# A change to a kernel

A Trainium2 kernel in raw Bass. Each change is traced through the code before it is run; then its result is given, and at the end why.

## The inputs

From the reference program:

~~~python
kernel_name = 'mk_decoder_preln_d1_seqx_r8_9339b6'
~~~

The reference program's inputs, by name, type and shape:

~~~text
x: float32 [16, 256, 128]
ctx_768: float32 [16, 1601, 96]
L0_attn_w_q: float32 [128, 128]
L0_attn_b_q: float32 [128]
L0_attn_w_k: float32 [128, 128]
L0_attn_b_k: float32 [128]
L0_attn_w_v: float32 [128, 128]
L0_attn_b_v: float32 [128]
L0_attn_w_out: float32 [128, 128]
L0_attn_b_out: float32 [128]
L0_xattn_Wq: float32 [128, 1024]
L0_xattn_Wk: float32 [96, 1024]
L0_xattn_Wv: float32 [96, 1024]
L0_xattn_Wo: float32 [1024, 128]
L0_xattn_bo: float32 [128]
L0_ffn_attention_mask: float32 [4, 1, 512, 512]
L0_ffn_position_ids: int32 [4, 512]
L0_ffn_router_w: float32 [128, 1]
L0_ffn_router_b: float32 [1]
L0_ffn_wq: float32 [128, 128]
L0_ffn_wk: float32 [128, 128]
L0_ffn_wv: float32 [128, 128]
L0_ffn_wo: float32 [128, 128]
L0_ffn_w1: float32 [128, 512]
L0_ffn_w2: float32 [512, 128]
L0_ffn_ln1: float32 [128]
L0_ffn_ln2: float32 [128]
~~~

## The kernel

This version passes the check below. Parts that the changes do not touch are left out, as marked.

~~~python
from contextlib import ExitStack
import numpy as np
import concourse.bass as bass
from concourse import mybir
F32 = mybir.dt.float32
BF16 = mybir.dt.bfloat16
I32 = mybir.dt.int32
ALU = mybir.AluOpType
ACT = mybir.ActivationFunctionType
AX_X = mybir.AxisListType.X
P = 128
B, S, D = 16, 256, 128
T = S // P
NC, DC = 1601, 96
H, DH = 16, 64
KT = 13
KP = -(-NC // KT)
KFULL = NC - (KP - 1) * KT
HP = H // 2
W2 = 2 * S
TILES = HP * KT
# ... lines 22 to 27 left out
LN_EPS, RMS_EPS = 1e-5, 1e-6
ROPE_BASE = 10000.0
PRING = 8
AV_LAG = 4
# ... lines 32 to 34 left out
class Engine:
    def __init__(self, eng, sem):
        self.eng, self.sem, self.n, self.seen = eng, sem, 0, {}
    def did(self, ins):
        self.n += 1
        ins.then_inc(self.sem, 1)
        return Mark(self.sem, self.n)
    def wait(self, *marks):
        for m in marks:
            if m is not None and self.seen.get(id(m.sem), 0) < m.value:
                self.eng.wait_ge(m.sem, m.value)
                self.seen[id(m.sem)] = m.value
# ... lines 47 to 53 left out
def build(nc, a, out):
    with ExitStack() as ctx:
        regions = [ctx.enter_context(ExitStack())]
        def sb(name, shape, dt=F32):
            return regions[-1].enter_context(nc.sbuf_tensor(name, shape, dt))
        def sem(name):
            return ctx.enter_context(nc.semaphore(name))
        PE = Engine(nc.tensor, sem("pe_steps"))
        AC = Engine(nc.scalar, sem("act_steps"))
        VE = Engine(nc.vector, sem("dve_steps"))
        PO = Engine(nc.gpsimd, sem("pool_steps"))
# ... lines 65 to 67 left out
        def load(key, dst, src, eng=sp):
            if key not in arrival:
                arrival[key] = Arrival(sem("in_" + key))
            return arrival[key].of(eng.dma_start(dst, src))
        PS = ctx.enter_context(nc.psum_tensor("PS", [P, 8, 512], F32))
        ident = sb("ident", [P, P])
# ... lines 74 to 81 left out
        wqT = sb("wqT", [P, P])
        wkT = sb("wkT", [P, P])
        wv = sb("wv", [P, P])
        woutT = sb("woutT", [P, P])
        wvo = sb("wvo", [P, P])
        cols = sb("cols", [P, 3])
        brow = sb("brow", [P, P])
        xbo = sb("xbo", [P, P])
        crow = sb("crow", [P, P])
        big = {n: (n, [P, HP, D if n in ("xWqT", "xWo") else DC]) for n in ("xWqT", "xWkT", "xWvT", "xWo")}
# ... lines 92 to 96 left out
        ln1r = sb("ln1r", [P, P])
        ln2r = sb("ln2r", [P, P])
        rwr = sb("rwr", [P, P])
        rbc = sb("rbc", [P, 1])
        posi = sb("posi", [P, MB, T], I32)
        msk = sb("msk", [P, MB, T, S])
        X = sb("X", [P, B * T, D])
        X3 = sb("X3", [P, B * T, D + 2])
# ... lines 105 to 115 stand in the diff
                    w_in = load("w", cols[:, i:i + 1], a[n].rearrange("(p o) -> p o", o=1), act)
                for n, t in (("b_out", brow), ("xbo", xbo), ("ln1", ln1r), ("ln2", ln2r)):
# ... lines 118 to 135 stand in the diff
        Cl = [sb(f"Cl{i}", [KP, KT, DC], BF16) for i in range(2)]
        ChT = [sb(f"ChT{i}", [DC + 2, KT, KP], BF16) for i in range(2)]
# ... lines 138 to 163 stand in the diff
            sp_wait = (c_split.get(b - 1),)
            SP.wait(*sp_wait)
            load("ctx", Cf[0:KP - 1, :, :], c[b, 0:last, :].rearrange("(p t) d -> p t d", t=KT))
            load("ctx", Cf[KP - 1:KP, 0:KFULL, :],
                 c[b, last:NC, :].rearrange("(o t) d -> o t d", o=1))
            return load("ctx", Cf[KP - 1:KP, KFULL:KT, :],
                        c[b, NC - (KT - KFULL):NC, :].rearrange("(o t) d -> o t d", o=1))
        c_split = {}
        ctx_in = {0: load_context(0)}
        for n, t in (("wq", fwq[:, 0, :]), ("wk", fwq[:, 1, :]), ("wv", fwv[:, :]), ("wo", fwo[:, :]),
                     ("w1", fw1[:, :]), ("w2", fw2[:, :, :])):
            src = a["f" + n]
            fw_in = load("fw", t, src.rearrange("(j p) n -> p j n", p=P) if n == "w2" else src)
        fw_in = load("fw", posi[:, :, :], a["position_ids"][:, 0:S].rearrange("b (p t) -> p b t", t=T))
        for mb in range(MB):
            fw_in = load("fw", msk[:, mb, :, :],
                         a["attention_mask"][mb, 0, 0:S, 0:S].rearrange("(p t) n -> p t n", t=T))
        def const(ins):
            m = PO.did(ins)
            PO.wait(m)
            return m
        const(pool.memset(ident[:, :], 0.0))
        const(pool.memset(identb[:, :], 0.0))
        const(pool.memset(lower[:, :, :, :], 1.0))
        m0 = const(pool.memset(headmask[:, :], 1.0))
        m0 = const(pool.memset(blockmask[:, :], 1.0))
        PO.wait(m0)
        for t in (ident, identb):
            ident_ready = const(pool.affine_select(out=t[:, :], in_=t[:, :], compare_op=ALU.not_equal, fill=1.0,
                                                    base=0, pattern=[[-1, P]], channel_multiplier=1))
        consts = const(pool.memset(minus_half[:, :], -0.5))
        for i in range(FD // 2):
            inv = float(np.float32(1.0) / np.power(np.float32(ROPE_BASE), np.float32(2 * i / FD)))
            const(pool.memset(inv_freq[:, i:i + 1], inv))
        for t in range(T):
            const(pool.affine_select(out=lower[:, t, :, :], in_=lower[:, t, :, :], compare_op=ALU.is_gt, fill=0.0,
                                      base=t, pattern=[[-1, T], [-T, P]], channel_multiplier=T))
        m1 = const(pool.affine_select(out=headmask[:, :], in_=headmask[:, :], compare_op=ALU.is_ge, fill=0.0,
                                       base=0, pattern=[[-FD, FH]], channel_multiplier=1))
        m2 = const(pool.affine_select(out=blockmask[:, :].rearrange("p (h d) -> p h d", d=FD),
# ... lines 204 to 206 left out
        PO.wait(m1, m2)
        const(pool.affine_select(out=headmask[:, :], in_=headmask[:, :], compare_op=ALU.is_ge, fill=0.0,
                                  base=FD - 1, pattern=[[FD, FH]], channel_multiplier=-1))
        const(pool.affine_select(out=blockmask[:, :].rearrange("p (h d) -> p h d", d=FD),
                                  in_=blockmask[:, :].rearrange("p (h d) -> p h d", d=FD),
                                  compare_op=ALU.is_ge, fill=0.0,
                                  base=31, pattern=[[32, 4], [0, FD]], channel_multiplier=-1))
        m3 = const(pool.iota(sloti[:, :], pattern=[[1, CAP]], base=0, channel_multiplier=0))
        PO.wait(m3)
        m4 = const(pool.tensor_copy(slots[:, :], sloti[:, :]))
        PO.wait(m4)
        const(pool.memset(slots[:, NSEL:CAP], -1.0))
# ... lines 219 to 227 stand in the diff
            PO.wait(m)
            return PO.did(pool.tensor_tensor(dst, dst, minus_half[:, 0:n], ALU.pow))
        PE.wait(w_in, ident_ready)
        pe.matmul(PS[:, 0, 0:P], wv[:, :], woutT[:, :], start=True, stop=True)
        made = PE.did(pe.matmul(PS[:, 1, 0:P], cols[:, 2:3].to_broadcast([P, P]), woutT[:, :], start=True, stop=True))
        VE.wait(made, w_in)
# ... lines 234 to 241 stand in the diff
                r = slice(DH * even, DH * even + DH)
                for j in range(4):
                    c = j * P
                    pe.matmul(PS[:, banks[even], c:c + DC], big["xWqT"][r, 4 * q + j, :], big["xWkT"][r, 4 * q + j, :],
                              start=True, stop=True)
                    mm = pe.matmul(PS[0:DC, banks[2 + even], c:c + D], big["xWvT"][r, 4 * q + j, :],
                                   big["xWo"][r, 4 * q + j, :], start=True, stop=True)
            made = PE.did(mm)
            AC.wait(made)
            VE.wait(made, consts)
# ... lines 252 to 389 stand in the diff
        PH = PF[:, :, :].bitcast(BF16).rearrange("p r (n w) -> p r n w", w=2)[:, :, :, 1]
# ... lines 391 to 402 stand in the diff
        x_marks = {}
        def split_context(b):
            i = b % 2
            PO.wait(ctx_in[b], av_used.get(b - 2), c_tr.get(b - 2))
            m = PO.did(pool.tensor_copy(Ch[i][:, :, 0:DC], Cf[:, :, :]))
            PO.wait(m)
            c_split[b] = PO.did(pool.tensor_tensor(Cl[i][:, :, :], Cf[:, :, :], Ch[i][:, :, 0:DC], ALU.subtract))
        c_tr, c_ready = {}, {}
        def transpose_context(b, part, t0, t1):
            i = b % 2
            src, dst = (Ch, ChT) if part == 0 else (Cl, ClT)
            bank = PS[0:DC, 7, :].bitcast(BF16)
            PE.wait(c_split[b], small_free[0], ident_ready)
            for t in range(t0, t1):
                m = pe.transpose(bank[:, (t - t0) * KP:(t - t0 + 1) * KP], src[i][:, t, 0:DC], identb[0:KP, 0:KP])
            c_tr[b] = PE.did(m)
            AC.wait(c_tr[b], st_used.get(b - 2), consts)
            m = AC.did(act.activation(dst[i][0:DC, t0:t1, :],
                                      bank[:, 0:(t1 - t0) * KP].rearrange("p (t k) -> p t k", k=KP), ACT.Copy))
            small_free[0] = c_ready[b] = m
# ... lines 423 to 431 stand in the diff
            hi = AC.did(act.activation(AH[i][0:DC, cols_], PS[0:DC, 7, :], ACT.Copy))
            VE.wait(hi)
            m = VE.did(dve.tensor_tensor(AL[i][:, cols_], PS[0:DC, 7, :], AH[i][0:DC, cols_], ALU.subtract))
# ... lines 435 to 441 stand in the diff
                m = pe.matmul(PS[:, MAXB[k] + n, 0:NKEY], AH[i][0:DC, ht * P:(ht + 1) * P], keys[:, c:c + NKEY],
                              start=True, stop=True)
            m = PE.did(m)
            max_used[b] = m
# ... lines 446 to 473 stand in the diff
            m = PE.did(pe.matmul(o, ClT[i][:, t, :], AH[i][0:DC, cols_], start=False, stop=True))
            st_used[b] = m
            AC.wait(m, av_done.get(n - PRING))
            exp_done[n] = st_free[k] = AC.did(act.activation(PF[:, r, :], o, ACT.Exp))
            if n % 2:
                VE.wait(exp_done[n], av_done.get(n - PRING))
                lo_done[n] = lo_done[n - 1] = VE.did(dve.tensor_tensor(
                    PL[:, r - 1:r + 1, :], PF[:, r - 1:r + 1, :], PH[:, r - 1:r + 1, :], ALU.subtract))
        def values_tile(n):
            b, hp, t = n // TILES, n % TILES // KT, n % KT
            i, r = b % 2, n % PRING
            rows = KP if t < KFULL else KP - 1
            PE.wait(exp_done[n], c_split[b])
            if t == 0:
                PE.wait(acc_free[0])
            c_hi, c_lo = Ch[i][0:rows, t, :], Cl[i][0:rows, t, :]
            pe.matmul(PS[0:DC + 1, 6, :], c_hi, PH[0:rows, r, :], start=(t == 0), stop=False)
            pe.matmul(PS[0:DC, 6, :], c_lo, PH[0:rows, r, :], start=False, stop=False)
            PE.wait(lo_done[n])
            m = PE.did(pe.matmul(PS[0:DC + 1, 6, :], c_hi, PL[0:rows, r, :], start=False, stop=(t == KT - 1)))
            av_done[n] = av_used[b] = m
# ... lines 495 to 523 stand in the diff
                                                    scale=1.0, scalar=0.0, op0=ALU.mult, op1=ALU.add,
# ... lines 525 to 536 stand in the diff
            VE.wait(sel_steps["row"], consts)
            for t in range(T):
                w = X3[:, T * b + t, D:D + 1]
                for j, op in enumerate((ALU.is_gt, ALU.is_ge)):
                    VE.did(dve.tensor_scalar(junk[:, 2 * t + j, :], row, w, None, op, ALU.add,
                                             accum_out=cnt[:, i, j, t:t + 1]))
                m = VE.did(dve.scalar_tensor_tensor(out=junk[:, 4 + t, :], in0=row, scalar=w,
                                                    in1=lower[:, t, :, :].rearrange("p u q -> p (u q)"),
                                                    op0=ALU.is_equal, op1=ALU.mult, accum_out=cnt[:, i, 2, t:t + 1]))
            small_free[0] = m
            VE.wait(m)
            VE.did(dve.tensor_tensor(rank[:, i, :], cnt[:, i, 0, :], cnt[:, i, 2, :], ALU.add))
            m = VE.did(dve.tensor_scalar(keep[:, i, :], cnt[:, i, 1, :], NSEL + 0.5, None, ALU.is_gt))
            VE.wait(m)
            for t in range(T):
                VE.did(dve.tensor_scalar(GT[:, T * b + t, :], slots[:, :], rank[:, i, t:t + 1], None, ALU.is_equal))
                m = VE.did(dve.scalar_tensor_tensor(out=X[:, T * b + t, :], in0=X3[:, T * b + t, 0:D],
# ... lines 554 to 577 stand in the diff
                split_context(b + 1)
# ... lines 579 to 605 stand in the diff
        for gq in range(NG):
            for b4 in range(4):
                for t in range(T):
                    tt = (4 * gq + b4) * T + t
                    r = slice(32 * b4, 32 * b4 + 32)
                    pe.matmul(PS[r, gq, 0:D + 2], GT[:, tt, :], X3[:, tt, :], start=(t == 0), stop=(t == T - 1))
                for t in range(T):
                    tt = (4 * gq + b4) * T + t
                    r = slice(32 * b4, 32 * b4 + 32)
                    m = pe.matmul(PS[r, 4 + gq, 0:S], GT[:, tt, :], msk[:, min(4 * gq + b4, MB - 1), t, :],
# ... lines 616 to 618 left out
            xs_ready = VE.did(dve.tensor_copy(XS[:, gq, :], PS[:, gq, 0:D + 2]))
            AC.wait(gathered)
            if gq == 0:
                mrow = sb("mrow", [P, NG, S])
            mrow_ready = AC.did(act.activation(mrow[:, gq, :], PS[:, 4 + gq, 0:S], ACT.Copy))
        ss = sb("ss", [P, 2, NG])
        hn = sb("hn", [P, NG, D])
        sq = sb("sq", [P, NG, D])
        def rmsnorm_rows(x_of, gain, which, after):
            VE.wait(after)
            for k in range(NG):
                m = VE.did(dve.tensor_tensor_reduce(out=sq[:, k, :], in0=x_of(k), in1=x_of(k), scale=1.0, scalar=0.0,
                                                    op0=ALU.mult, op1=ALU.add, accum_out=ss[:, which, k:k + 1]))
            r = rsqrt(ss[:, which, :], ss[:, which, :], NG, 1.0 / D, RMS_EPS, m)
            VE.wait(r)
            for k in range(NG):
                m = VE.did(dve.scalar_tensor_tensor(out=hn[:, k, :], in0=x_of(k), scalar=ss[:, which, k:k + 1],
                                                    in1=gain[:, :], op0=ALU.mult, op1=ALU.mult))
            return m
        def transpose_rows(dst, src_of, bank, after):
            PE.wait(*after)
            for k in range(NG):
                m = pe.transpose(PS[:, bank, k * P:(k + 1) * P], src_of(k), ident[:, :])
            m = PE.did(m)
            AC.wait(m)
# ... lines 644 to 653 left out
        VE.wait(xs_ready, consts)
# ... lines 655 to 661 left out
        for part in TURN:
# ... lines 663 to 674 left out
        AC.wait(m)
# ... lines 676 to 703 left out
        AC.wait(m)
# ... lines 705 to 709 left out
        AC.wait(hnT_ready)
# ... lines 711 to 729 left out
        PO.wait(qk_ready, trig_ready)
# ... lines 731 to 757 left out
        for gq in range(NG):
            for b4 in range(4):
                b = 4 * gq + b4
                VE.wait(fkT_ready, kx_used.get(b - 4))
# ... lines 762 to 780 left out
            AC.wait(m)
# ... lines 782 to 790 left out
        for gq in range(NG):
# ... lines 792 to 795 left out
            AC.wait(m)
# ... lines 797 to 824 left out
        PO.wait(sel_steps[B - 1])
# ... lines 826 to 840 left out
        for f in range(F // P):
            m = PE.did(pe.matmul(PS[:, tbank[f], :], fw1[:, f * P:(f + 1) * P], hn2T[:, :], start=True, stop=True))
            AC.wait(m)
# ... lines 844 to 858 left out
        for g2 in range(2):
# ... lines 860 to 873 left out
            last = stored.of(sp.dma_start(out_dram[:, 8 * g2:8 * g2 + 8, :, :], X4[:, 8 * g2:8 * g2 + 8, :, :]))
        SP.wait(last)
# ... lines 876 to 902 left out
~~~

## The check

Each version is built for the chip and then run in the instruction-level simulator with its race detector on. The run must end, and the outputs must be finite and agree with the reference within bounds. A version can fail by a data race, a semaphore race, a deadlock, NaN or inf, wrong values, a read of memory that it has not written, or a refusal by the build. The simulator fills memory that was never written with NaN and refuses most reads of bytes that still belong to an earlier tile.

## Change 1, to the kernel above

~~~diff
--- before.py
+++ after.py
@@ -105,11 +105,10 @@
         GT = sb("GT", [P, B * T, CAP])
         x_dram = a["x"].rearrange("b (p t) d -> p b t d", t=T)
         X4 = X[:, :, :].rearrange("p (b t) d -> p b t d", t=T)
-        NPAIR = B // 2
         x_in = []
-        for pr in range(NPAIR):
-            x_in.append(load(f"x{pr}", X4[:, 2 * pr:2 * pr + 2, :, :], x_dram[:, 2 * pr:2 * pr + 2, :, :]))
-            if pr == 0:
+        for b in range(B):
+            x_in.append(load(f"x{b}", X4[:, b, :, :], x_dram[:, b, :, :]))
+            if b == 0:
                 for n, t in (("w_qT", wqT), ("w_kT", wkT), ("w_v", wv), ("w_outT", woutT)):
                     w_in = load("w", t[:, :], a[n], act)
                 for i, n in enumerate(("b_q", "b_k", "b_v")):
@@ -118,18 +117,18 @@
                     w_in = load("w", t[:, :], a[n].rearrange("(o n) -> o n", o=1).to_broadcast([P, P]), act)
                 w_in = load("w", rwr[:, :], a["router_w"].rearrange("n o -> o n").to_broadcast([P, P]), act)
                 w_in = load("w", rbc[:, :], a["router_b"].rearrange("(o n) -> o n", o=1).to_broadcast([P, 1]), act)
-        stats = sb("stats", [P, 4, 6])
-        mv = sb("mv", [P, 2, 4, 2])
-        rstd = sb("rstd", [P, 2, 4])
+        stats = sb("stats", [P, 3, T, 6])
+        mv = sb("mv", [P, 3, T, 2])
+        rstd = sb("rstd", [P, 3, T])
         junk = sb("junk", [P, 8, S], BF16)
         cnt = sb("cnt", [P, 2, 3, T])
         wraw = sb("wraw", [P, 2, T])
         keep = sb("keep", [P, 2, T])
         rank = sb("rank", [P, 2, T])
         regions.append(ctx.enter_context(ExitStack()))
-        X2T = sb("X2T", [P, B, S])
-        G = sb("G", [P, H, DC])
-        M = sb("M", [DC + 1, H, D + 1])
+        X2T = sb("X2T", [P, 2, B, S], BF16)
+        G = sb("G", [P, 2, H, DC], BF16)
+        M = sb("M", [DC + 1, 2, H, D + 1], BF16)
         rxa = sb("rxa", [P, 2, T])
         Cf = sb("Cf", [KP, KT, DC])
         Ch = [sb(f"Ch{i}", [KP, KT, DC + 1], BF16) for i in range(2)]
@@ -138,26 +137,26 @@
         ClT = [sb(f"ClT{i}", [DC, KT, KP], BF16) for i in range(2)]
         AH = [sb(f"AH{i}", [DC + 2, H * S], BF16) for i in range(2)]
         AL = [sb(f"AL{i}", [DC, H * S], BF16) for i in range(2)]
-        U = [sb(f"U{i}", [DC + 1, W2]) for i in range(2)]
+        U = [sb(f"U{i}", [DC + 1, 2, W2], BF16) for i in range(2)]
         pmax = sb("pmax", [P, 2, H * T, 2])
         nmax = sb("nmax", [P, 2, H * T])
         mh = sb("mh", [H * T, P], BF16)
         ml = sb("ml", [H * T, P], BF16)
+        xn = sb("xn", [P, T, D])
+        xT = sb("xT", [P, S])
+        qT = sb("qT", [P, S])
+        kT = sb("kT", [P, S])
+        vp = sb("vp", [P, T, D])
+        nm = sb("nm", [P, T])
+        den = sb("den", [P, T])
+        rden = sb("rden", [P, T])
+        ex = sb("ex", [P, T, S])
+        exT = sb("exT", [P, T, T, P])
+        xn2 = sb("xn2", [P, T, D])
         regions.append(ctx.enter_context(ExitStack()))
         big = {n: sb(*v) for n, v in big.items()}
         for n in big:
             big_in = load("xw", big[n][:, :, :], a[n].rearrange("(j p) n -> p j n", p=P), act)
-        xn = sb("xn", [P, 2, 4, D])
-        xT = sb("xT", [P, 2, W2])
-        qT = sb("qT", [P, 2, W2])
-        kT = sb("kT", [P, 2, W2])
-        vp = sb("vp", [P, 2, 4, D])
-        nm = sb("nm", [P, 2, 4])
-        den = sb("den", [P, 2, 4])
-        rden = sb("rden", [P, 2, 4])
-        ex = sb("ex", [P, 2, T, S])
-        exT = sb("exT", [P, 2, T, T, P])
-        xn2 = sb("xn2", [P, 2, 4, D])
         def load_context(b):
             c = a["ctx_768"]
             last = (KP - 1) * KT
@@ -219,9 +218,8 @@
         for i in range(2):
             const(pool.memset(ChT[i][DC:DC + 2, :, :], 1.0))
             const(pool.memset(Ch[i][:, :, DC:DC + 1], 1.0))
-        m5 = const(pool.memset(M[:, :, :], 0.0))
-        PO.wait(m5)
-        consts = const(pool.memset(M[DC:DC + 1, :, D:D + 1], 1.0))
+        const(pool.memset(M[:, :, :, :], 0.0))
+        consts = const(pool.memset(M[DC:DC + 1, 0, :, D:D + 1], 1.0))
         def rsqrt(dst, var, n, scale, eps, after):
             PO.wait(after)
             m = PO.did(pool.tensor_scalar(dst, var, scale, eps, ALU.mult, ALU.add))
@@ -234,8 +232,8 @@
         VE.did(dve.tensor_copy(wvo[:, :], PS[:, 0, 0:P]))
         wvo_ready = VE.did(dve.tensor_tensor(crow[:, :], PS[:, 1, 0:P], brow[:, :], ALU.add))
         PE.wait(big_in, wvo_ready)
-        G2 = G[:, :, :].rearrange("p (j e) c -> p e j c", e=2)
-        M2 = M[:, :, :].rearrange("p (j e) c -> p e j c", e=2)
+        G2 = G[:, :, :, :].rearrange("p w (j e) c -> p w e j c", e=2)
+        M2 = M[:, :, :, :].rearrange("p w (j e) c -> p w e j c", e=2)
         for q in range(2):
             banks = ((2, 3, 4, 5), (6, 7, 0, 1))[q]
             for even in range(2):
@@ -252,138 +250,121 @@
             for even in range(2):
                 g4 = PS[:, banks[even], :].rearrange("p (h c) -> p h c", c=P)[:, :, 0:DC]
                 m4_ = PS[0:DC, banks[2 + even], :].rearrange("p (h c) -> p h c", c=P)
-                g_done = AC.did(act.activation(G2[:, even, 4 * q:4 * q + 4, :], g4, ACT.Copy, scale=DH ** -0.5))
-                m_done = VE.did(dve.tensor_copy(M2[0:DC, even, 4 * q:4 * q + 4, 0:D], m4_))
-        weights_done = (g_done, m_done)
-        ln_turn = [0]
+                js = slice(4 * q, 4 * q + 4)
+                g_hi = AC.did(act.activation(G2[:, 0, even, js, :], g4, ACT.Copy, scale=DH ** -0.5))
+                m_hi = AC.did(act.activation(M2[0:DC, 0, even, js, 0:D], m4_, ACT.Copy))
+                VE.wait(g_hi, m_hi)
+                VE.did(dve.scalar_tensor_tensor(out=G2[:, 1, even, js, :], in0=g4, scalar=DH ** -0.5,
+                                                in1=G2[:, 0, even, js, :], op0=ALU.mult, op1=ALU.subtract))
+                weights_done = VE.did(dve.tensor_tensor(M2[0:DC, 1, even, js, 0:D], m4_,
+                                                        M2[0:DC, 0, even, js, 0:D], ALU.subtract))
         ln_last = {}
-        def layernorm(x_of, dst_of, n, after):
-            i = ln_turn[0] % 2
-            ln_turn[0] += 1
-            VE.wait(*after)
-            VE.wait(ln_last.get("stats"), ln_last.get(i))
-            for k in range(n):
-                m = VE.did(dve.bn_stats(stats[:, k, :], x_of(k)))
-            VE.wait(m)
-            for k in range(n):
-                m = VE.did(dve.bn_aggr(mv[:, i, k, :], stats[:, k, :]))
-            ln_last["stats"] = m
-            r = rsqrt(rstd[:, i, 0:n], mv[:, i, 0:n, 1], n, 1.0, LN_EPS, m)
-            VE.wait(r)
-            for k in range(n):
-                m = VE.did(dve.tensor_scalar(dst_of(k), x_of(k), mv[:, i, k, 0:1], rstd[:, i, k:k + 1],
-                                             ALU.subtract, ALU.mult))
-            ln_last[i] = m
+        def norm_stats(which, b, x_mark):
+            VE.wait(x_mark, ln_last.get(which))
+            for t in range(T):
+                m = VE.did(dve.bn_stats(stats[:, which, t, :], X[:, T * b + t, :]))
+            VE.wait(m)
+            for t in range(T):
+                m = VE.did(dve.bn_aggr(mv[:, which, t, :], stats[:, which, t, :]))
+            ln_last["rstd", which] = rsqrt(rstd[:, which, :], mv[:, which, :, 1], T, 1.0, LN_EPS, m)
+        def norm_apply(which, b, dst_of, dst_free=None):
+            VE.wait(ln_last["rstd", which], dst_free)
+            for t in range(T):
+                m = VE.did(dve.tensor_scalar(dst_of(t), X[:, T * b + t, :], mv[:, which, t, 0:1],
+                                             rstd[:, which, t:t + 1], ALU.subtract, ALU.mult))
+            ln_last[which] = m
             return m
-        st = [dict() for _ in range(NPAIR + 6)]
+        small_free = [weights_done]
         SA_SCALE = float(D) ** -0.5
-        def g(p, k):
-            return st[p].get(k) if p >= 0 else None
-        def sa_norm(p):
-            i = p % 2
-            st[p]["xn"] = layernorm(lambda k: X[:, 4 * p + k, :], lambda k: xn[:, i, k, :], 4,
-                                    (x_in[p], g(p - 2, "xT_made")))
-        def sa_project(p):
-            i = p % 2
-            PE.wait(st[p]["xn"], ident_ready, *weights_done, g(p - 1, "xT"), g(p - 1, "x2T_ev"))
-            for k in range(4):
-                m = pe.transpose(PS[:, 0, k * P:(k + 1) * P], xn[:, i, k, :], ident[:, :])
-            st[p]["xT_made"] = PE.did(m)
-            AC.wait(st[p]["xT_made"], g(p - 2, "v_made"))
-            st[p]["xT"] = AC.did(act.activation(xT[:, i, :], PS[:, 0, :], ACT.Copy))
-            PE.wait(st[p]["xT"], w_in, wvo_ready,
-                    g(p - 1, "q"), g(p - 1, "k"), g(p - 1, "v"))
-            q_made = PE.did(pe.matmul(PS[:, 1, :], wqT[:, :], xT[:, i, :], start=True, stop=True))
-            k_made = PE.did(pe.matmul(PS[:, 2, :], wkT[:, :], xT[:, i, :], start=True, stop=True))
-            for k in range(4):
-                m = pe.matmul(PS[:, 3, k * P:(k + 1) * P], xT[:, i, k * P:(k + 1) * P], wvo[:, :], start=True, stop=True)
-            st[p]["v_made"] = PE.did(m)
-            AC.wait(q_made, g(p - 2, "s_made"))
-            st[p]["q"] = AC.did(act.activation(qT[:, i, :], PS[:, 1, :], ACT.Identity, bias=cols[:, 0:1]))
-            VE.wait(k_made, g(p - 2, "s_made"))
-            st[p]["k"] = VE.did(dve.tensor_scalar(kT[:, i, :], PS[:, 2, :], cols[:, 1:2], None, ALU.add))
-            VE.wait(st[p]["v_made"], g(p - 2, "o_made"))
-            st[p]["v"] = VE.did(dve.tensor_copy(vp[:, i, :, :], PS[:, 3, :].rearrange("p (k d) -> p k d", d=D)))
-        def sa_scores(p):
-            i = p % 2
-            PE.wait(st[p]["q"], st[p]["k"])
-            for j in range(2):
-                PE.wait(g(p - 1, f"ex{j}"))
+        sa = {}
+        bo_added, x2T_ready = {}, {}
+        def sa_transpose(b):
+            PE.wait(sa["xn"], ident_ready, small_free[0])
+            for t in range(T):
+                m = pe.transpose(PS[:, 7, t * P:(t + 1) * P], xn[:, t, :], ident[:, :])
+            sa["xn_read"] = PE.did(m)
+            AC.wait(sa["xn_read"], sa.get("xT_read"))
+            small_free[0] = sa["xT"] = AC.did(act.activation(xT[:, :], PS[:, 7, 0:S], ACT.Copy))
+        def sa_query_key(b):
+            PE.wait(sa["xT"], w_in, small_free[0])
+            pe.matmul(PS[:, 7, 0:S], wqT[:, :], xT[:, :], start=True, stop=True)
+            m = PE.did(pe.matmul(PS[:, 7, S:2 * S], wkT[:, :], xT[:, :], start=True, stop=True))
+            VE.wait(m, sa.get("scores"))
+            q = VE.did(dve.tensor_scalar(qT[:, :], PS[:, 7, 0:S], cols[:, 0:1], SA_SCALE, ALU.add, ALU.mult))
+            AC.wait(m, q, sa.get("scores"))
+            small_free[0] = sa["qk"] = AC.did(act.activation(kT[:, :], PS[:, 7, S:2 * S], ACT.Identity,
+                                                             bias=cols[:, 1:2]))
+        def sa_value(b):
+            PE.wait(wvo_ready, small_free[0])
+            for t in range(T):
+                m = pe.matmul(PS[:, 7, t * P:(t + 1) * P], xT[:, t * P:(t + 1) * P], wvo[:, :], start=True, stop=True)
+            sa["xT_read"] = PE.did(m)
+            AC.wait(sa["xT_read"], sa.get("out"))
+            small_free[0] = sa["v"] = AC.did(act.activation(vp[:, :, :], PS[:, 7, 0:T * D].rearrange(
+                "p (t d) -> p t d", d=D), ACT.Copy))
+        def sa_scores(b):
+            PE.wait(sa["qk"], small_free[0])
+            for t in range(T):
+                m = pe.matmul(PS[:, 7, t * S:(t + 1) * S], qT[:, t * P:(t + 1) * P], kT[:, :], start=True, stop=True)
+            sa["scores"] = PE.did(m)
+            VE.wait(sa["scores"], sa.get("ex"))
+            m = VE.did(dve.tensor_reduce(nm[:, :], PS[:, 7, :].rearrange("p (t n) -> p t n", n=S), AX_X, ALU.max,
+                                         negate=True))
+            AC.wait(m, sa.get("ex_read"), sa.get("x1"))
+            for t in range(T):
+                m = AC.did(act.activation(ex[:, t, :], PS[:, 7, t * S:(t + 1) * S], ACT.Exp,
+                                          bias=nm[:, t:t + 1], accum_out=den[:, t:t + 1]))
+            small_free[0] = sa["ex"] = m
+        def sa_turn(b):
+            PE.wait(sa["ex"], small_free[0])
+            for kt in range(T):
                 for t in range(T):
-                    c = j * S + t * P
-                    m = pe.matmul(PS[:, 4 + j, t * S:(t + 1) * S], qT[:, i, c:c + P], kT[:, i, j * S:(j + 1) * S],
-                                  start=True, stop=True)
-                st[p]["s_made"] = PE.did(m)
-                VE.wait(st[p]["s_made"], g(p - 2, f"ex{j}"))
-                m = VE.did(dve.tensor_reduce(nm[:, i, 2 * j:2 * j + 2],
-                                             PS[:, 4 + j, :].rearrange("p (t n) -> p t n", n=S), AX_X, ALU.max,
-                                             negate=True))
-                PO.wait(m)
-                m = PO.did(pool.tensor_scalar(nm[:, i, 2 * j:2 * j + 2], nm[:, i, 2 * j:2 * j + 2], SA_SCALE, 0.0,
-                                              ALU.mult, ALU.add))
-                AC.wait(m, g(p - 1, f"exT_made{j}"), g(p - 2, "x1"))
-                for t in range(T):
-                    k = 2 * j + t
-                    m = AC.did(act.activation(ex[:, j, t, :], PS[:, 4 + j, t * S:(t + 1) * S], ACT.Exp,
-                                              bias=nm[:, i, k:k + 1], scale=SA_SCALE, accum_out=den[:, i, k:k + 1]))
-                st[p][f"ex{j}"] = m
-        def sa_output(p):
-            i = p % 2
-            for j in range(2):
-                PE.wait(st[p][f"ex{j}"], g(p - 1 if j == 0 else p, "exT"))
+                    c = (kt * T + t) * P
+                    m = pe.transpose(PS[:, 7, c:c + P], ex[:, t, kt * P:(kt + 1) * P], ident[:, :])
+            sa["ex_read"] = PE.did(m)
+            AC.wait(sa["ex_read"], sa.get("out"))
+            small_free[0] = sa["exT"] = AC.did(act.activation(
+                exT[:, :, :, :], PS[:, 7, :].rearrange("p (k t q) -> p k t q", k=T, t=T), ACT.Copy))
+            PO.wait(sa["xn"], wvo_ready)
+            for t in range(T):
+                m = PO.did(pool.tensor_tensor(X[:, T * b + t, :], X[:, T * b + t, :], crow[:, :], ALU.add))
+            sa["x+c"] = m
+        def sa_output(b):
+            PE.wait(sa["exT"], sa["v"], small_free[0])
+            for t in range(T):
                 for kt in range(T):
-                    for t in range(T):
-                        c = (kt * T + t) * P
-                        m = pe.transpose(PS[:, 6, c:c + P], ex[:, j, t, kt * P:(kt + 1) * P], ident[:, :])
-                st[p][f"exT_made{j}"] = PE.did(m)
-                AC.wait(st[p][f"exT_made{j}"], g(p - 1, "o_made"))
-                st[p]["exT"] = AC.did(act.activation(exT[:, j, :, :, :],
-                                                     PS[:, 6, :].rearrange("p (k t q) -> p k t q", k=T, t=T), ACT.Copy))
-                PE.wait(st[p]["exT"], st[p]["v"], g(p - 1, "x1"))
-                for t in range(T):
-                    for kt in range(T):
-                        m = pe.matmul(PS[:, 7, (2 * j + t) * P:(2 * j + t + 1) * P], exT[:, j, kt, t, :],
-                                      vp[:, i, 2 * j + kt, :], start=(kt == 0), stop=(kt == T - 1))
-                st[p]["o_made"] = PE.did(m)
-            PO.wait(st[p]["xn"], wvo_ready)
-            for k in range(4):
-                m = PO.did(pool.tensor_tensor(X[:, 4 * p + k, :], X[:, 4 * p + k, :], crow[:, :], ALU.add))
-            VE.wait(st[p]["ex1"], g(p - 2, "x1"))
-            r = VE.did(dve.reciprocal(rden[:, i, :], den[:, i, :]))
-            VE.wait(st[p]["o_made"], m, r)
-            for k in range(4):
-                m = VE.did(dve.scalar_tensor_tensor(out=X[:, 4 * p + k, :], in0=PS[:, 7, k * P:(k + 1) * P],
-                                                    scalar=rden[:, i, k:k + 1], in1=X[:, 4 * p + k, :],
+                    m = pe.matmul(PS[:, 7, t * P:(t + 1) * P], exT[:, kt, t, :], vp[:, kt, :],
+                                  start=(kt == 0), stop=(kt == T - 1))
+            sa["out"] = PE.did(m)
+            VE.wait(sa["ex"])
+            r = VE.did(dve.reciprocal(rden[:, :], den[:, :]))
+            VE.wait(sa["out"], sa["x+c"], r)
+            for t in range(T):
+                m = VE.did(dve.scalar_tensor_tensor(out=X[:, T * b + t, :], in0=PS[:, 7, t * P:(t + 1) * P],
+                                                    scalar=rden[:, t:t + 1], in1=X[:, T * b + t, :],
                                                     op0=ALU.mult, op1=ALU.add))
-            st[p]["x1"] = m
-        def sa_norm2(p):
-            i = p % 2
-            m = layernorm(lambda k: X[:, 4 * p + k, :], lambda k: xn2[:, i, k, :], 4,
-                          (st[p]["x1"], g(p - 2, "x2T_made")))
+            small_free[0] = sa["x1"] = m
+        def sa_norm2(b):
+            sa["xn2"] = m = norm_apply(1, b, lambda t: xn2[:, t, :], sa.get("xn2_read"))
             PO.wait(m)
-            for k in range(4):
-                st[p]["bo"] = PO.did(pool.tensor_tensor(X[:, 4 * p + k, :], X[:, 4 * p + k, :], xbo[:, :], ALU.add))
-            PE.wait(m, g(min(p + 3, NPAIR - 1), "xT"), g(p - 1, "x2T_ev"))
-            for k in range(4):
-                m = pe.transpose(PS[:, 0, k * P:(k + 1) * P], xn2[:, i, k, :], ident[:, :])
-            st[p]["x2T_made"] = PE.did(m)
-            AC.wait(st[p]["x2T_made"])
-            m = AC.did(act.activation(X2T[:, 2 * p:2 * p + 2, :],
-                                      PS[:, 0, :].rearrange("p (b s) -> p b s", s=S), ACT.Copy))
-            st[p]["x2T_ev"] = m
-            return m
-        x2T_ready = {}
-        for s in range(NPAIR + 3):
-            if s >= 3:
-                x2T_ready[s - 3] = sa_norm2(s - 3)
-            if s < NPAIR:
-                sa_norm(s)
-            if 0 <= s - 2 < NPAIR:
-                sa_output(s - 2)
-            if 0 <= s - 1 < NPAIR:
-                sa_scores(s - 1)
-            if s < NPAIR:
-                sa_project(s)
+            for t in range(T):
+                bo_added[b] = PO.did(pool.tensor_tensor(X[:, T * b + t, :], X[:, T * b + t, :], xbo[:, :], ALU.add))
+        def sa_finish(b):
+            PE.wait(sa["xn2"], small_free[0])
+            for t in range(T):
+                m = pe.transpose(PS[:, 7, t * P:(t + 1) * P], xn2[:, t, :], ident[:, :])
+            sa["xn2_read"] = PE.did(m)
+            AC.wait(sa["xn2_read"])
+            m = AC.did(act.activation(X2T[:, 0, b, :], PS[:, 7, 0:S], ACT.Copy))
+            VE.wait(m)
+            small_free[0] = x2T_ready[b] = VE.did(dve.tensor_tensor(X2T[:, 1, b, :], PS[:, 7, 0:S], X2T[:, 0, b, :],
+                                                                    ALU.subtract))
+        def self_attention(b):
+            def first_norm():
+                sa["xn"] = norm_apply(0, b, lambda t: xn[:, t, :], sa.get("xn_read"))
+            return [lambda: norm_stats(0, b, x_in[b]), first_norm] + [
+                lambda f=f: f(b) for f in (sa_transpose, sa_query_key, sa_value, sa_scores, sa_turn, sa_output)
+            ] + [lambda: norm_stats(1, b, sa["x1"]), lambda: sa_norm2(b), lambda: sa_finish(b)]
         regions.pop().close()
         PF = sb("PF", [KP, PRING, W2])
         PL = sb("PL", [KP, PRING, W2], BF16)
@@ -391,12 +372,9 @@
         MAXB = {0: 0, 1: 2}
         NQ = 4
         NKEY = KT * KP // NQ
-        small_free = [st[NPAIR - 1]["x1"]]
-        max_free = {0: st[NPAIR - 1]["x2T_ev"], 1: st[NPAIR - 1]["v"]}
-        max_free[0] = [st[NPAIR - 1]["x2T_ev"], st[NPAIR - 1]["q"], st[NPAIR - 1]["k"]]
-        max_free[1] = [st[NPAIR - 1]["v"], st[NPAIR - 1]["k"]]
-        st_free = {0: st[NPAIR - 1]["ex0"], 1: st[NPAIR - 1]["ex1"]}
-        acc_free = [st[NPAIR - 1]["exT"]]
+        max_free = {0: weights_done, 1: weights_done}
+        st_free = {0: weights_done, 1: weights_done}
+        acc_free = [weights_done]
         av_done, exp_done, lo_done = {}, {}, {}
         u_free = {0: None, 1: None}
         max_used, st_used, av_used = {}, {}, {}
@@ -423,9 +401,11 @@
         a_ready = {}
         def make_queries(b, hp):
             i = b % 2
-            PE.wait(x2T_ready[b // 2], small_free[0], g_done)
+            PE.wait(x2T_ready[b], small_free[0], weights_done)
             for j in range(2):
-                m = pe.matmul(PS[0:DC, 7, j * S:(j + 1) * S], G[:, 2 * hp + j, :], X2T[:, b, :], start=True, stop=True)
+                for n, (w, x) in enumerate(((0, 0), (0, 1), (1, 0))):
+                    m = pe.matmul(PS[0:DC, 7, j * S:(j + 1) * S], G[:, w, 2 * hp + j, :], X2T[:, x, b, :],
+                                  start=(n == 0), stop=(n == 2))
             m = PE.did(m)
             cols_ = slice(hp * W2, (hp + 1) * W2)
             AC.wait(m, st_used.get(b - 2))
@@ -435,7 +415,7 @@
             small_free[0] = a_ready[(b, hp)] = m
         def max_chunk(b, ht, half):
             i, k = b % 2, (2 * ht + half) % 2
-            PE.wait(c_ready[b], a_ready[(b, ht // 4)], *max_free[k])
+            PE.wait(c_ready[b], a_ready[(b, ht // 4)], max_free[k])
             keys = ChT[i][0:DC, :, :].rearrange("p t k -> p (t k)")
             for n in range(2):
                 c = (2 * half + n) * NKEY
@@ -446,28 +426,33 @@
             VE.wait(m)
             m = VE.did(dve.tensor_reduce(pmax[:, i, ht, half:half + 1], PS[:, MAXB[k]:MAXB[k] + 2, 0:NKEY],
                                          mybir.AxisListType.XY, ALU.max))
-            max_free[k] = [m]
-            x_marks["pmax"] = m
-        m_in = {}
-        def finish_max(b):
+            max_free[k] = m
+            pmax_done[b] = m
+        m_in, m_last, nmax_done, pmax_done = {}, [None], {}, {}
+        def reduce_max(b, h0, h1):
             i = b % 2
-            VE.wait(x_marks["pmax"])
-            m = VE.did(dve.tensor_reduce(nmax[:, i, :], pmax[:, i, :, :], AX_X, ALU.max, negate=True))
-            PE.wait(m, small_free[0])
-            m = PE.did(pe.transpose(PS[0:H * T, 7, 0:P], nmax[:, i, :], ident[:, :]))
-            AC.wait(m, m_in.get(b - 1))
-            hi = AC.did(act.activation(mh[:, :], PS[0:H * T, 7, 0:P], ACT.Copy))
-            VE.wait(hi, m_in.get(b - 1))
-            lo = VE.did(dve.tensor_tensor(ml[:, :], PS[0:H * T, 7, 0:P], mh[:, :], ALU.subtract))
+            VE.wait(pmax_done[b])
+            nmax_done[b] = VE.did(dve.tensor_reduce(nmax[:, i, T * h0:T * h1], pmax[:, i, T * h0:T * h1, :], AX_X,
+                                                    ALU.max, negate=True))
+        def place_max(b, h0, h1):
+            i, n = b % 2, T * (h1 - h0)
+            PE.wait(nmax_done[b], small_free[0])
+            m = PE.did(pe.transpose(PS[0:n, 7, 0:P], nmax[:, i, T * h0:T * h1], ident[:, :]))
+            AC.wait(m, m_last[0])
+            hi = AC.did(act.activation(mh[0:n, :], PS[0:n, 7, 0:P], ACT.Copy))
+            VE.wait(hi, m_last[0])
+            lo = VE.did(dve.tensor_tensor(ml[0:n, :], PS[0:n, 7, 0:P], mh[0:n, :], ALU.subtract))
             small_free[0] = lo
             SP.wait(hi, lo, st_used.get(b - 2))
-            load("negmax", AH[i][DC:DC + 1, :], mh[:, :])
-            m_in[b] = load("negmax", AH[i][DC + 1:DC + 2, :], ml[:, :])
+            load("negmax", AH[i][DC:DC + 1, h0 * S:h1 * S], mh[0:n, :])
+            m_last[0] = load("negmax", AH[i][DC + 1:DC + 2, h0 * S:h1 * S], ml[0:n, :])
+            for hp in range(h0 // 2, h1 // 2):
+                m_in[b, hp] = m_last[0]
         def scores_tile(n):
             b, hp, t = n // TILES, n % TILES // KT, n % KT
             i, k, r = b % 2, n % 2, n % PRING
             cols_ = slice(hp * W2, (hp + 1) * W2)
-            PE.wait(m_in[b], a_ready[(b, hp)], c_ready[b], st_free[k])
+            PE.wait(m_in[b, hp], a_ready[(b, hp)], c_ready[b], st_free[k])
             o = PS[0:KP, 4 + k, :]
             pe.matmul(o, ChT[i][:, t, :], AH[i][:, cols_], start=True, stop=False)
             pe.matmul(o, ChT[i][0:DC, t, :], AL[i][:, cols_], start=False, stop=False)
@@ -495,29 +480,33 @@
             if t == KT - 1:
                 k = (b * HP + hp) % 2
                 AC.wait(m, u_free[k])
-                acc_free[0] = u_ready[(b, hp)] = AC.did(act.activation(U[k][:, :], PS[0:DC + 1, 6, :], ACT.Copy))
+                hi = AC.did(act.activation(U[k][:, 0, :], PS[0:DC + 1, 6, :], ACT.Copy))
+                VE.wait(hi, u_free[k])
+                acc_free[0] = u_ready[(b, hp)] = VE.did(dve.tensor_tensor(U[k][:, 1, :], PS[0:DC + 1, 6, :],
+                                                                          U[k][:, 0, :], ALU.subtract))
         u_ready, x2_ready = {}, {}
         def project_head(b, h):
             k = (b * HP + h // 2) % 2
-            PE.wait(u_ready[(b, h // 2)], small_free[0], m_done)
+            PE.wait(u_ready[(b, h // 2)], small_free[0], weights_done)
             for t in range(T):
                 c = (h % 2) * S + t * P
-                m = pe.matmul(PS[:, 7, t * (D + 1):(t + 1) * (D + 1)], U[k][:, c:c + P], M[:, h, :],
-                              start=True, stop=True)
+                for n, (w, u) in enumerate(((0, 0), (1, 0), (0, 1))):
+                    m = pe.matmul(PS[:, 7, t * (D + 1):(t + 1) * (D + 1)], U[k][:, u, c:c + P], M[:, w, h, :],
+                                  start=(n == 0), stop=(n == 2))
             m = PE.did(m)
             u_free[k] = m
             o = PS[:, 7, 0:T * (D + 1)].rearrange("p (t n) -> p t n", n=D + 1)
             VE.wait(m, x_marks.get(("acc", h % 2)))
             m = VE.did(dve.reciprocal(rxa[:, h % 2, :], o[:, :, D]))
-            VE.wait(m, x_marks.get("acc"), st[b // 2]["bo"])
+            VE.wait(m, x_marks.get("acc"), bo_added[b])
             for t in range(T):
                 m = VE.did(dve.scalar_tensor_tensor(out=X[:, T * b + t, :], in0=o[:, t, 0:D],
                                                     scalar=rxa[:, h % 2, t:t + 1], in1=X[:, T * b + t, :],
                                                     op0=ALU.mult, op1=ALU.add))
             small_free[0] = x_marks["acc"] = x_marks[("acc", h % 2)] = x2_ready[b] = m
         sel_steps = {}
-        def select_norm(b):
-            m = layernorm(lambda k: X[:, T * b + k, :], lambda k: X3[:, T * b + k, 0:D], T, (x2_ready[b],))
+        def select_weights(b):
+            m = norm_apply(2, b, lambda t: X3[:, T * b + t, 0:D])
             VE.wait(m, w_in, fw_in)
             for t in range(T):
                 m = VE.did(dve.tensor_tensor_reduce(out=junk[:, 6 + t, 0:D], in0=X3[:, T * b + t, 0:D], in1=rwr[:, :],
@@ -525,12 +514,15 @@
                                                     accum_out=wraw[:, b % 2, t:t + 1]))
             VE.wait(m)
             VE.did(dve.tensor_copy(X3[:, T * b:T * b + T, D + 1], posi[:, min(b, MB - 1), :]))
-            m = VE.did(dve.tensor_scalar(X3[:, T * b:T * b + T, D], wraw[:, b % 2, :], rbc[:, 0:1], None, ALU.add))
-            PE.wait(m, small_free[0])
+            sel_steps["w"] = VE.did(dve.tensor_scalar(X3[:, T * b:T * b + T, D], wraw[:, b % 2, :], rbc[:, 0:1], None,
+                                                      ALU.add))
+        def select_row(b):
+            PE.wait(sel_steps["w"], small_free[0])
             for t in range(T):
                 m = pe.transpose(PS[:, 7, t * P:(t + 1) * P], X3[:, T * b + t, D:D + 1].to_broadcast([P, P]),
                                  ident[:, :])
             sel_steps["row"] = PE.did(m)
+            select_rank(b)
         def select_rank(b):
             i = b % 2
             row = PS[:, 7, 0:S]
@@ -554,24 +546,39 @@
                                                     scalar=keep[:, i, t:t + 1], in1=X[:, T * b + t, :],
                                                     op0=ALU.mult, op1=ALU.add))
             sel_steps[b] = m
-        def prepare(b):
-            todo = [lambda t0=t0, part=part: transpose_context(b, part, t0, min(t0 + 7, KT))
+        def maxima(b, h0, h1):
+            return [lambda ht=ht, half=half: max_chunk(b, ht, half) for ht in range(T * h0, T * h1)
+                    for half in range(2)] + [lambda: reduce_max(b, h0, h1), lambda: place_max(b, h0, h1)]
+        def transposes_of(b):
+            return [lambda t0=t0, part=part: transpose_context(b, part, t0, min(t0 + 7, KT))
                     for part in range(2) for t0 in (0, 7)]
-            todo += [lambda hp=hp: make_queries(b, hp) for hp in range(HP)]
-            todo += [lambda ht=ht, half=half: max_chunk(b, ht, half) for ht in range(H * T) for half in range(2)]
-            return todo + [lambda: finish_max(b)]
+        def queries_of(b, first, last):
+            return [lambda hp=hp: make_queries(b, hp) for hp in range(first, last)]
+        def mixed(*lists):
+            keyed = [((k + 0.5) / len(steps), n, step) for n, steps in enumerate(lists) for k, step in enumerate(steps)]
+            return [step for _, _, step in sorted(keyed, key=lambda x: x[:2])]
+        EARLY = 4
         split_context(0)
         ctx_in[1] = load_context(1)
         split_context(1)
-        for step in prepare(0):
+        for step in mixed(self_attention(0), transposes_of(0)) + queries_of(0, 0, 2) + maxima(0, 0, EARLY):
             step()
         TOTAL = B * TILES
-        START = AV_LAG + 8
+        START = AV_LAG + 6
+        END = TILES - 6
         for n in range(TOTAL + AV_LAG):
             b, k = n // TILES, n % TILES
             if k == 0 and b < B:
-                todo = prepare(b + 1) if b + 1 < B else []
-                given = 0
+                todo, given, start = [], 0, START
+                if b == 0:
+                    start = 0
+                    todo = queries_of(0, 2, HP)
+                    for h in range(EARLY, H, EARLY):
+                        todo += maxima(0, h, h + EARLY)
+                    todo = mixed(todo, self_attention(1))
+                if b + 1 < B:
+                    ahead = transposes_of(b + 1) + queries_of(b + 1, 0, HP) + maxima(b + 1, 0, H)
+                    todo += mixed(ahead, self_attention(b + 2)) if b + 2 < B else ahead
             if k == 0 and 1 <= b and b + 1 < B:
                 ctx_in[b + 1] = load_context(b + 1)
             if k == AV_LAG and 1 <= b and b + 1 < B:
@@ -579,27 +586,27 @@
             if n < TOTAL:
                 scores_tile(n)
             if n >= AV_LAG:
-                v = n - AV_LAG
-                values_tile(v)
+                values_tile(n - AV_LAG)
             if n < TOTAL:
-                want = max(0, min(len(todo), (k - START + 1) * len(todo) // (TILES - 8 - START)))
+                want = max(0, min(len(todo), (k - start + 1) * len(todo) // (END - start)))
                 while given < want:
                     todo[given]()
                     given += 1
-            w = n - AV_LAG - 3
-            for late, j in ((0, 0), (2, 1)):
-                w = n - AV_LAG - 2 - late
-                if w >= 0 and w % KT == KT - 1:
-                    project_head(w // TILES, 2 * (w % TILES // KT) + j)
-            w = n - AV_LAG - 8
-            if w >= 0 and w % TILES == TILES - 1:
-                select_norm(w // TILES)
-                select_rank(w // TILES)
+            done = n - AV_LAG - (KT - 1)
+            for late, j in ((2, 0), (4, 1)):
+                if done >= late and (done - late) % KT == 0:
+                    w = (done - late) // KT
+                    project_head(w // HP, 2 * (w % HP) + j)
+            for late, step in ((5, lambda q: norm_stats(2, q, x2_ready[q])), (7, select_weights), (10, select_row)):
+                w = n - AV_LAG - (TILES - 1) - late
+                if w >= 0 and w % TILES == 0:
+                    step(w // TILES)
         project_head(B - 1, H - 2)
         project_head(B - 1, H - 1)
-        select_norm(B - 1)
-        select_rank(B - 1)
-        every = [sel_steps[B - 1], small_free[0], acc_free[0], *max_free[0], *max_free[1], st_free[0], st_free[1]]
+        norm_stats(2, B - 1, x2_ready[B - 1])
+        select_weights(B - 1)
+        select_row(B - 1)
+        every = [sel_steps[B - 1], small_free[0], acc_free[0], max_free[0], max_free[1], st_free[0], st_free[1]]
         PE.wait(*every)
         regions.pop().close()
         XS = sb("XS", [P, NG, D + 2])
~~~

### Trace

1. The hunks, in order.
 - x loads become 16 keys `x0`..`x15`, one batch each.
 - `stats`, `mv` and `rstd` get a leading index of 3.
 - `X2T`, `G`, `M` and `U` become bf16 high/low pairs.
 - The attention tiles shrink to one batch and move to the middle region.
 - The `M` memsets lose the explicit `m5` wait and cover both halves.
 - The evacuation of the weight products moves `M`'s high half to ScalarE and its low half to VectorE.
 - The layernorm is split, and self-attention is cut into steps on bank 7 under `small_free`.
 - The bank marks become single marks, and queries and projections become three-term sums.
 - The maxima are placed per head range.
 - Selection is split in three, and the schedule is rewritten with `mixed`.

2. Space. Old inner region: `big` is 2·4096 + 2·3072 = 14336 bytes, plus eight tiles of 4096, about 46 KiB. The new middle region gains about 10 KiB, and the inner one keeps 14 KiB. `X2T` is still 16·256·4 = 2·16·256·2 = 16384 bytes, and `G`, `M` and `U` also keep their byte counts. `PF` and `PL` need 16 + 8 = 24 KiB over the freed `big`, so middle growth plus these is 34 KiB against 46 before. The printed tiles give no overflow.

3. Does dropping `PO.wait(m5)` let the ones overtake the zeros? `const` runs `m = PO.did(ins)` and then `PO.wait(m)`. The zeros have therefore completed before `pool.memset(M[DC:DC+1, 0, :, D:D+1], 1.0)` is issued. Closed by `const` itself. The rebound `consts` is the mark of that last memset.

4. Who writes `M` next? In the loop over `q`, the waits are `AC.wait(made)` and `VE.wait(made, consts)`. Before the change, the writer of `M2[0:DC, ...]` was `dve.tensor_copy`, behind `consts`. Now `m_hi = AC.did(act.activation(M2[0:DC, 0, even, js, 0:D], m4_, ACT.Copy))` is on ScalarE, whose only wait in that place is `made`. Does `made` imply the Pool memset of `M`?

5. Follow `made` backwards for q = 0. The PE stream has waited on `w_in`, `ident_ready`, `big_in` and `wvo_ready`.
 - `w_in` and `big_in` are DMA arrivals issued by `load(..., act)` with no Pool wait.
 - `wvo_ready` is a VectorE step after `VE.wait(made, w_in)`, again no Pool mark.
 - `ident_ready` is the Pool mark of the `identb` affine_select.

 So PE, and ScalarE through it, knows Pool only up to `identb`. The full memset `const(pool.memset(M[:, :, :, :], 0.0))` writes partitions 0..96 of both halves, including the bytes of `M2[0:DC, 0, even, 0:4, 0:D]`. No mark orders it with the ScalarE write.

6. Can the VectorE wait cover it? `VE.wait(g_hi, m_hi)` makes VectorE follow ScalarE, not the reverse. At q = 1, PE issues into banks 6, 7, 0, 1 without waiting on q = 0's VectorE results, and ScalarE waits that new `made`. ScalarE's four `m_hi` writes, even = 0 and 1 for q = 0 and 1, are all unordered with the Pool memset. The Trainium skill says that the engines run in parallel and synchronize only through semaphores, so timing (long `xw` loads) is not an order. The first real ScalarE wait on `consts` printed after this is in `transpose_context`, too late. If the memset landed late it would also erase the high half. `G` is not memset, so `g_hi` has no such conflict.

7. PSUM in the same loop. For even = 0 ScalarE reads banks 2 and 4, then VectorE reads them after `VE.wait(g_hi, m_hi)`. ScalarE's even = 1 reads are banks 3 and 5. Different banks, so nothing collides. `in0=g4` with an SBUF `in1` is one PSUM input, which VectorE permits. `weights_done` is the last VectorE step and follows every `g_hi` and `m_hi`, so PE readers behind it are covered.

8. Self-attention reuse, b = 0, 1, 15. Each bank-7 user begins with `PE.wait(..., small_free[0])` and each evacuation sets it. In `sa_query_key` VectorE reads columns 0:256 and ScalarE reads 256:512 of one bank, and `AC.wait(m, q, ...)` orders them. `den` is rewritten only after `sa.get("x1")`, which follows the reciprocal. `xn` waits `xn_read`, `xT` waits `xT_read`, `vp` and `exT` wait `out`, and `xn2` waits `xn2_read`. These close. Scaling moved into `qT`, so `nm` without the Pool multiply is the right bias.

9. Schedule. At b = 0, `todo` has 6 queries, three groups of 18 and 11 attention steps, 71, then 78 + 11 = 89 more: 160 in `END - start` = 98 trips. Tile n = 26 needs `m_in[0, 2]`. By n = 25, 26·160//98 = 42 steps are given, and the first group ends near the 28th. Tile 52 has 86 given, beyond all 71. `x2T_ready[1]` exists before `queries_of(1)`. For a middle batch, attention of b + 2 is finished in batch b. No missing mark.

10. `place_max`: with 4 heads n = 8 rows, 8·128 = 1024 = 4·256 columns, matching. `mh` and `ml` reuse waits `m_last[0]`, and the next `negmax` load follows those writes, so the shared semaphore's total is reached before it rises again.

11. Weighing. Regions, bank marks, attention tiles and schedule hold on the printed lines. The one open access is the ScalarE write of `M`'s high half against the Pool zeroing of the same bytes. The wait on `consts` stayed with VectorE when the writer moved. It is met first, in the setup, and is unordered on every schedule, so the race detector should report a data race on `M`.

Verdict before the run: it fails with a data race (chance of passing: 13 in 100).

### Result

The version failed with a data race.

~~~text
RaceCondition: Single-core race (core 0)
WRITE(M) without proper synchronization with prior op WRITE(M) which is Pool instruction #31, but this WRITE is only synchronized with Pool instructions through #12.
Prior Instruction I-150 :  PL Memset wait:S[pool_steps]>=25 out=[dt.bfloat16@M_set:[[4128, 97], [1, 4128]]] mode=Const constant=0  update:S[pool_steps]++1
Current Instruction I-184 : ACT Activation out=[dt.bfloat16@M_set:[[4128, 96], [258, 4], [1, 128]]] in=[dt.float32@PS_set+2048:[[4096, 96], [1, 512]], 0, 1, 0] func=ActivationFunctionType.Copy  update:S[act_steps]++1
~~~

## Trying a fix

Steps 4 to 6 found this. I-150 is the Pool zeroing of `M`, Pool instruction #31; I-184 is `m_hi`'s ScalarE write on 96 partitions, ordered only through #12. ScalarE needs `consts` before its first write to `M`; `VE.wait(made, consts)` covers the low half.

~~~diff
--- before.py
+++ after.py
@@ -246,5 +246,5 @@
                                    big["xWo"][r, 4 * q + j, :], start=True, stop=True)
             made = PE.did(mm)
-            AC.wait(made)
+            AC.wait(made, consts)
             VE.wait(made, consts)
             for even in range(2):
~~~

`consts` marks the last Pool memset of `M`, issued after the zeroing had completed, so all four `m_hi` writes follow both. No Pool step up to that mark waits for ScalarE, so no cycle arises, and no tile or count changes. The run stopped in the setup: a fault in the self-attention steps, the schedule or the bf16 accuracy could still be hidden. The printed marks there appear to close, so a pass is likely. Chance of passing: 85 in 100.

The patched version passed the check.

The run confirms that the wait on `consts` ends the race; the patched version was not run on a chip. The patch cures the fault and keeps the change. It gives up a possible overlap: `g_hi`, which writes `G`, now also waits for the `M` memsets. A wait between `g_hi` and `m_hi` would spare the first `g_hi`, and moving both memsets of `M` ahead of the `ident_ready` steps is another possible place.

## Why change 1 failed

A write that moves to another engine leaves its old waits behind. With no barrier or explicit drain between the two writes, the new engine must reach the earlier writer's mark itself or through the marks that it waits for. The rule comes from the message, and the Trainium skill agrees: engines run in parallel and are ordered only by semaphores. Before the change, VectorE's own wait on `consts` protected the copy.

A chip has the same hole: a late memset would zero part of the high half of `M`. Whether the long `big` loads would hide it is not run.

The trace in hindsight. The verdict was right, by the right cause. Steps 4 to 6 decided it, and they hold.

One number is false. Step 9: "Tile 52 has 86 given". At n = 51, the last trip before that tile is issued, 52·160//98 = 84 steps are given; 86 is reached after it. 84 is still beyond 71, so the close stands.

The patched version differs from the failing one by the one wait alone. Its pass settles in the simulator the open doubts on bank 7, the attention tiles and the schedule. No second fault showed.

To carry over. When a change moves a write from one engine to another, list the waits the old writer had and check that the new engine reaches each one that guards the moved write, itself or through the marks that it waits for. A setup memset of the same tile is one such case.
